# A change to a kernel

A Trainium2 kernel in Tile for eight cores. Each change is traced through the code before it is run; then its result is given, and at the end why.

## The inputs

From the reference program:

~~~python
kernel_name = 'mk_decoder_postln_d1_seqx_r8_ae8476'
~~~

The reference program's inputs, by name, type and shape, before any split over the cores:

~~~text
x: bfloat16 [16, 56, 128]
ctx_1024: bfloat16 [16, 1500, 128]
mask_1x1xSxS2_ff0: bfloat16 [1, 1, 56, 1500]
L0_attn_Wq: bfloat16 [128, 128]
L0_attn_bq: bfloat16 [128]
L0_attn_Wk: bfloat16 [128, 128]
L0_attn_bk: bfloat16 [128]
L0_attn_Wv: bfloat16 [128, 128]
L0_attn_bv: bfloat16 [128]
L0_attn_Wo: bfloat16 [128, 128]
L0_attn_bo: bfloat16 [128]
L0_attn_slopes: bfloat16 [16]
L0_xattn_Wq: bfloat16 [128, 128]
L0_xattn_bq: bfloat16 [128]
L0_xattn_Wk: bfloat16 [128, 128]
L0_xattn_bk: bfloat16 [128]
L0_xattn_Wv: bfloat16 [128, 128]
L0_xattn_bv: bfloat16 [128]
L0_xattn_Wo: bfloat16 [128, 128]
L0_xattn_bo: bfloat16 [128]
L0_ffn_shared_w1: bfloat16 [512, 128]
L0_ffn_shared_b1: bfloat16 [512]
L0_ffn_shared_w2: bfloat16 [128, 512]
L0_ffn_shared_b2: bfloat16 [128]
L0_ffn_router_w: bfloat16 [8, 128]
L0_ffn_router_b: bfloat16 [8]
L0_ffn_spec_w1: bfloat16 [8, 512, 128]
L0_ffn_spec_b1: bfloat16 [8, 512]
L0_ffn_spec_w2: bfloat16 [8, 128, 512]
L0_ffn_spec_b2: bfloat16 [8, 128]
~~~

## The kernel

This version passes the check below.

~~~python
import math
import ml_dtypes
import numpy as np
import concourse.bass as bass
import concourse.tile as tile
from concourse import mybir
BF = mybir.dt.bfloat16
F32 = mybir.dt.float32
AF = mybir.ActivationFunctionType
ALU = mybir.AluOpType
AX = mybir.AxisListType
NB = 2
Q = 56
TOK = NB * Q
D = 128
KT = 12
KP = 125
SK = 1500
NE = 8
FF = 512
REM = 12
EPS = 1e-5
GROUPS = [list(range(8))]
CORES = ("core_a", "core_b", "hbm")
def input_shard_spec():
    return {
        "x": (CORES, None, None),
        "ctx_1024": (CORES, None, None),
        "L0_ffn_spec_w1": (CORES, None, None),
        "L0_ffn_spec_w2": (CORES, None, None),
    }
def _tables():
    p = np.arange(128)
    own = ((p[:, None] % 64) // 8 == np.arange(8)[None, :]).astype(np.float32)
    kpos = np.zeros((128, 64), np.float32)
    lim = np.zeros((128, 2), np.float32)
    for base in (0, 64):
        kpos[base, :Q] = np.arange(Q) - (Q - 1)
        kpos[base + 1, :Q] = np.arange(Q)
        lim[base, 1] = 3e38
        lim[base + 1, 0] = -3e38
    m4 = ((p[:, None] % 32) // 8 == np.arange(4)[None, :]).astype(np.float32)
    bt = np.concatenate([np.eye(128, dtype=np.float32), own, kpos, lim, m4], axis=1)
    return bt.astype(ml_dtypes.bfloat16)
def kernel(tc, ins, outs):
    nc = tc.nc
    PE, DVE, ACT, POOL, SP = nc.tensor, nc.vector, nc.scalar, nc.gpsimd, nc.sync
    ins = {k: v[tuple(slice(None) for _ in v.shape)] for k, v in ins.items()}
    out = outs[0][:, :, :]
    bt_np = _tables()
    bt_d = nc.inline_tensor(bt_np, name="bt_tab")
    NBT = bt_np.shape[1]
    with (
        tc.sbuf_pool(name="cst", bufs=1) as cst,
        tc.sbuf_pool(name="wrk", bufs=1) as wrk,
        tc.sbuf_pool(name="prob", bufs=3) as prob,
        tc.manual_schedule(),
    ):
        psA_cm = tc.psum_pool(name="psA", bufs=8)
        psA = psA_cm.__enter__()
        def bank(name, dtype=F32):
            return psA.tile([128, 512] if dtype == F32 else [128, 1024], dtype, name=name, tag="a", bufs=8)
        bt = cst.tile([128, NBT], BF, name="bt")
        x_sb = cst.tile([TOK, D], BF, name="x_sb")
        w1 = [cst.tile([128, D], BF, name=f"w1_{i}") for i in range(4)]
        w2 = [cst.tile([128, D], BF, name=f"w2_{i}") for i in range(4)]
        ctxT = [cst.tile([128, SK], BF, name=f"ctxT{b}") for b in range(NB)]
        ctxr = cst.tile([NB * REM, D], BF, name="ctxr")
        bcol = [cst.tile([128, 1], BF, name=f"bcol{i}") for i in range(6)]
        sl = cst.tile([128, 8], BF, name="sl")
        msk = cst.tile([Q, SK], BF, name="msk")
        rtw = cst.tile([NE, D], BF, name="rtw")
        shw1 = cst.tile([128, 4, D], BF, name="shw1")
        shw2 = cst.tile([128, FF], BF, name="shw2")
        spw1 = cst.tile([128, 4, D], BF, name="spw1")
        spw2 = cst.tile([128, FF], BF, name="spw2")
        zrow = cst.tile([128, 3, D], BF, name="zrow")
        b2m = cst.tile([128, D], BF, name="b2m")
        b1r = cst.tile([128, D], BF, name="b1r")
        ones = cst.tile([128, 32], BF, name="ones")
        one0 = cst.tile([128, TOK], BF, name="one0")
        epsc = cst.tile([128, 1], F32, name="epsc")
        mhalf = cst.tile([128, 1], F32, name="mhalf")
        xT = wrk.tile([128, NB, 64], BF, name="xT")
        v1 = wrk.tile([128, 16, NB, 9], BF, name="v1")
        combp = wrk.tile([128, 128], BF, name="combp")
        SP.dma_start(out=x_sb[:], in_=ins["x"].rearrange("b q d -> (b q) d"))
        ACT.dma_start(out=bt[:], in_=bt_d[:, :])
        SP.dma_start(out=w1[0][:], in_=ins["L0_attn_Wq"])
        ACT.dma_start(out=w1[1][:], in_=ins["L0_attn_Wk"])
        SP.dma_start_transpose(out=ctxT[0][:, :SK - REM], in_=ins["ctx_1024"][0, :SK - REM])
        ACT.dma_start(out=w1[2][:], in_=ins["L0_attn_Wv"])
        ACT.dma_start(out=w2[1][:], in_=ins["L0_xattn_Wk"])
        ACT.preload_act_table_set("natural_log_exp_and_others")
        ACT.dma_start(out=w1[3][:], in_=ins["L0_attn_Wo"])
        ACT.dma_start(out=w2[2][:], in_=ins["L0_xattn_Wv"])
        SP.dma_start(out=ctxr[:], in_=ins["ctx_1024"][:, SK - REM:])
        SP.dma_start(out=w2[0][:], in_=ins["L0_xattn_Wq"])
        SP.dma_start(out=spw1[:], in_=ins["L0_ffn_spec_w1"][0].rearrange("(c p) d -> p c d", c=4))
        SP.dma_start(out=spw2[:], in_=ins["L0_ffn_spec_w2"][0])
        SP.dma_start(out=msk[:], in_=ins["mask_1x1xSxS2_ff0"][0, 0])
        SP.dma_start_transpose(out=ctxT[1][:, :SK - REM], in_=ins["ctx_1024"][1, :SK - REM])
        SP.dma_start(out=shw1[:], in_=ins["L0_ffn_shared_w1"].rearrange("(c p) d -> p c d", c=4))
        SP.dma_start(out=shw2[:], in_=ins["L0_ffn_shared_w2"])
        SP.dma_start(out=w2[3][:], in_=ins["L0_xattn_Wo"])
        for r in range(2):
            POOL.dma_start(out=sl[64 * r:64 * r + 64, :],
                           in_=ins["L0_attn_slopes"][8 * r:8 * r + 8].unsqueeze(0).to_broadcast([64, 8]))
        for i, n in enumerate(["L0_attn_bq", "L0_attn_bk", "L0_attn_bv", "L0_xattn_bk", "L0_xattn_bq", "L0_xattn_bv"]):
            POOL.dma_start(out=bcol[i][:], in_=ins[n].unsqueeze(1))
        DVE.memset(xT[:], 0.0)
        DVE.memset(v1[:], 0.0)
        for b in range(NB):
            DVE.memset(v1[64 * b:64 * b + Q, :, b, 8:9], 1.0)
        DVE.memset(epsc[:], EPS)
        DVE.memset(one0[:], 0.0)
        DVE.memset(one0[0:1, :], 1.0)
        DVE.memset(zrow[:], 0.0)
        DVE.memset(b1r[:], 0.0)
        DVE.memset(b2m[:], 0.0)
        DVE.memset(combp[:], 0.0)
        DVE.memset(combp[:, 8:9], 1.0)
        DVE.memset(ones[:], 1.0)
        DVE.memset(mhalf[:], -0.5)
        for i, n in enumerate(["L0_attn_bo", "L0_xattn_bo"]):
            POOL.dma_start(out=zrow[0:1, i], in_=ins[n].unsqueeze(0))
        POOL.dma_start(out=b2m[0:8], in_=ins["L0_ffn_spec_b2"])
        POOL.dma_start(out=b2m[8:9], in_=ins["L0_ffn_shared_b2"].unsqueeze(0))
        POOL.dma_start(out=zrow[0:1, 2, :NE], in_=ins["L0_ffn_router_b"].unsqueeze(0))
        POOL.dma_start(out=rtw[:], in_=ins["L0_ffn_router_w"])
        POOL.dma_start(out=b1r[0:4], in_=ins["L0_ffn_shared_b1"].rearrange("(c p) -> c p", c=4))
        POOL.dma_start(out=b1r[4:36], in_=ins["L0_ffn_spec_b1"].rearrange("e (c p) -> (e c) p", c=4))
        o = 0
        ident = bt[:, o:o + 128]; o += 128
        own8 = bt[:, o:o + 8]; o += 8
        kpos = bt[:, o:o + 64]; o += 64
        lim = bt[:, o:o + 2]; o += 2
        m4 = bt[:, o:o + 4]; o += 4
        def ln_stats(r, name):
            st = wrk.tile([TOK, 6], F32, name=name + "_st")
            mv = wrk.tile([TOK, 2], F32, name=name + "_mv")
            DVE.bn_stats(out=st[:], in_=r)
            DVE.bn_aggr(out=mv[:], in_=st[:])
            return mv
        def rstd_act(mv, name):
            rs = wrk.tile([TOK, 1], F32, name=name + "_rs")
            lv = wrk.tile([TOK, 1], F32, name=name + "_lv")
            ACT.activation(out=lv[:], in_=mv[:, 1:2], func=AF.Ln, bias=epsc[:TOK, 0:1])
            ACT.activation(out=rs[:], in_=lv[:], func=AF.Exp, scale=-0.5)
            return rs
        def rstd_pool(mv, name):
            rs = wrk.tile([TOK, 1], F32, name=name + "_rs")
            ve = wrk.tile([TOK, 1], F32, name=name + "_ve")
            DVE.tensor_scalar(out=ve[:], in0=mv[:, 1:2], scalar1=EPS, scalar2=None, op0=ALU.add)
            POOL.tensor_tensor(out=rs[:], in0=ve[:], in1=mhalf[:TOK], op=ALU.pow)
            return rs
        def normalise(mv, rs, r, o):
            DVE.tensor_scalar(out=o, in0=r, scalar1=mv[:, 0:1], scalar2=rs[:, 0:1], op0=ALU.subtract, op1=ALU.mult)
        def w_T(w, name, evict):
            pt = bank(name + "_p", BF)
            PE.transpose(pt[:, :D], w[:], ident)
            t = cst.tile([128, D], BF, name=name)
            evict(t[:], pt[:, :D])
            return t[:]
        def by_dve(o, i):
            DVE.tensor_copy(out=o, in_=i)
        def by_act(o, i):
            ACT.activation(out=o, in_=i, func=AF.Copy)
        def q_scale(qps, bias, name):
            qs = wrk.tile([128, TOK], BF, name=name + "_s")
            DVE.tensor_scalar(out=qs[:], in0=qps, scalar1=bias, scalar2=1.0 / math.sqrt(8.0), op0=ALU.add, op1=ALU.mult)
            return qs
        def q_block(qs, b, name):
            t = wrk.tile([128, 8, Q], BF, name=f"{name}_{b}")
            DVE.tensor_tensor(out=t[:], in0=qs[:, Q * b:Q * b + Q].unsqueeze(1).to_broadcast([128, 8, Q]),
                              in1=own[:], op=ALU.mult)
            return t
        own = cst.tile([128, 8, Q], BF, name="own")
        DVE.tensor_copy(out=own[:], in_=own8.unsqueeze(2).to_broadcast([128, 8, Q]))
        px = bank("px", BF)
        PE.transpose(px[:, :TOK], x_sb[:], ident[:TOK, :TOK])
        DVE.tensor_copy(out=xT[:, :, :Q], in_=px[:, :TOK].rearrange("p (b q) -> p b q", b=NB))
        wqT = w_T(w1[0], "wqT", by_dve)
        wkT = w_T(w1[1], "wkT", by_act)
        pq = bank("pq")
        PE.matmul(pq[:, :128], wqT, xT[:].rearrange("p b q -> p (b q)"), start=True, stop=True)
        pk = bank("pk")
        PE.matmul(pk[:, :128], wkT, xT[:].rearrange("p b q -> p (b q)"), start=True, stop=True)
        wvT = w_T(w1[2], "wvT", by_act)
        kT = wrk.tile([128, NB, 64], BF, name="kT")
        qs1 = wrk.tile([128, NB, Q], BF, name="qs1")
        DVE.tensor_scalar(out=qs1[:], in0=pq[:, :128].rearrange("p (b q) -> p b q", b=NB)[:, :, :Q], scalar1=bcol[0][:, 0:1],
                          scalar2=1.0 / math.sqrt(8.0), op0=ALU.add, op1=ALU.mult)
        ACT.activation(out=kT[:].rearrange("p b q -> p (b q)"), in_=pk[:, :128], func=AF.Identity, bias=bcol[1][:, 0:1])
        qs1f = qs1[:].rearrange("p b q -> p (b q)")
        qb1 = [q_block(qs1f, b, "qb1") for b in range(NB)]
        pv = bank("pv")
        PE.matmul(pv[:, :D], xT[:].rearrange("p b q -> p (b q)"), wvT, start=True, stop=True)
        slc = cst.tile([128, 8], BF, name="slc")
        DVE.tensor_scalar(out=slc[:], in0=sl[:], scalar1=lim[:, 0:1], scalar2=lim[:, 1:2], op0=ALU.max, op1=ALU.min)
        slr = cst.tile([128, 8, Q], BF, name="slr")
        ACT.activation(out=slr[:], in_=slc[:].unsqueeze(2).to_broadcast([128, 8, Q]), func=AF.Copy)
        s1 = [bank(f"s1_{r}") for r in range(2)]
        for b in range(NB):
            for r in range(2):
                PE.matmul(s1[r][64 * b:64 * b + 64, :448], kT[64 * r:64 * r + 64, b],
                          qb1[b][64 * r:64 * r + 64].rearrange("p h q -> p (h q)"), start=True, stop=False)
        for r in range(2):
            for b in range(NB):
                PE.matmul(s1[r][64 * b:64 * b + 64, :448], kpos[64 * r:64 * r + 64, :],
                          slr[64 * r:64 * r + 64].rearrange("p h q -> p (h q)"), start=False, stop=True)
        for b in range(NB):
            (by_act if b else by_dve)(v1[64 * b:64 * b + Q, :, b, 0:8], pv[64 * b:64 * b + Q, :D].rearrange("p (h d) -> p h d", d=8))
        p1 = wrk.tile([128, 2, 8, Q], BF, name="p1")
        for r in range(2):
            ACT.activation(out=p1[:, r].rearrange("p h q -> p (h q)"), in_=s1[r][:, :448], func=AF.Exp)
        wk2T = w_T(w2[1], "wk2T", by_dve)
        woT = w_T(w1[3], "woT", by_dve)
        prx = bank("prx", BF)
        PE.transpose(prx[:, :NB * REM], ctxr[:], ident[:NB * REM, :NB * REM])
        for b in range(NB):
            DVE.tensor_copy(out=ctxT[b][:, SK - REM:], in_=prx[:, REM * b:REM * b + REM])
        k2 = [cst.tile([128, SK], BF, name=f"k2_{b}") for b in range(NB)]
        v2 = [cst.tile([KP, KT, D], BF, name=f"v2_{b}") for b in range(NB)]
        def keys(b, h, evict):
            t = bank(f"pk2_{b}{h}")
            PE.matmul(t[:, :500], wk2T, ctxT[b][:, 500 * h:500 * h + 500], start=True, stop=True)
            if evict == "act":
                ACT.activation(out=k2[b][:, 500 * h:500 * h + 500], in_=t[:, :500], func=AF.Identity, bias=bcol[3][:, 0:1])
            else:
                DVE.tensor_scalar(out=k2[b][:, 500 * h:500 * h + 500], in0=t[:, :500], scalar1=bcol[3][:, 0:1],
                                  scalar2=None, op0=ALU.add)
        def values_in(b, h, t):
            for i in range(4):
                k = 4 * h + i
                PE.matmul(t[:KP, 128 * i:128 * i + 128], ctxT[b][:, KP * k:KP * k + KP], wv2T, start=True, stop=True)
            DVE.tensor_copy(out=v2[b][:, 4 * h:4 * h + 4].rearrange("p t d -> p (t d)"), in_=t[:KP, :])
        keys(0, 0, "dve")
        pn = bank("pn")
        for r in range(2):
            for h in range(8):
                e = 8 * r + h
                PE.matmul(pn[:Q, 18 * e:18 * e + 18], p1[:, r, h], v1[:, e].rearrange("p b n -> p (b n)"), start=True, stop=True)
        pn4 = pn[:Q, :288].rearrange("p (h b n) -> p h b n", h=16, b=NB)
        rd1 = wrk.tile([Q, 16, NB], F32, name="rd1")
        DVE.reciprocal(out=rd1[:], in_=pn4[:, :, :, 8])
        on1 = wrk.tile([Q, NB, 16, 8], BF, name="on1")
        DVE.tensor_tensor(out=on1[:].rearrange("p b h d -> p h b d"), in0=pn4[:, :, :, 0:8],
                          in1=rd1[:].unsqueeze(3).to_broadcast([Q, 16, NB, 8]), op=ALU.mult)
        for h in range(1, 3):
            keys(0, h, "act")
        pot = bank("pot", BF)
        for b in range(NB):
            PE.transpose(pot[:, Q * b:Q * b + Q], on1[:, b].rearrange("p h d -> p (h d)"), ident[:Q, :Q])
        oT = wrk.tile([128, TOK], BF, name="oT")
        DVE.tensor_scalar(out=oT[:], in0=pot[:, :TOK], scalar1=bcol[2][:, 0:1], scalar2=None, op0=ALU.add)
        po1 = bank("po1")
        PE.matmul(po1[:TOK, :D], one0[:], zrow[:, 0], start=True, stop=False)
        PE.matmul(po1[:TOK, :D], oT[:], woT, start=False, stop=True)
        r1 = wrk.tile([TOK, D], F32, name="r1")
        DVE.tensor_tensor(out=r1[:], in0=po1[:TOK, :D], in1=x_sb[:], op=ALU.add)
        mv1 = ln_stats(r1[:], "ln1")
        rs1 = rstd_act(mv1, "ln1")
        wv2T = w_T(w2[2], "wv2T", by_dve)
        wq2T = w_T(w2[0], "wq2T", by_dve)
        pm = bank("pm", BF)
        for t in range(KT):
            PE.transpose(pm[:KP, 64 * t:64 * t + Q], msk[:, KP * t:KP * t + KP], ident[:Q, :Q])
        em = cst.tile([KP, KT, Q], BF, name="em")
        ACT.activation(out=em[:], in_=pm[:KP, :768].rearrange("p (t q) -> p t q", t=KT)[:, :, :Q], func=AF.Exp)
        for h in range(3):
            keys(1, h, "act")
        x1b = wrk.tile([TOK, D], BF, name="x1b")
        normalise(mv1, rs1, r1[:], x1b[:])
        x1 = wrk.tile([TOK, D], F32, name="x1")
        px1 = bank("px1", BF)
        PE.transpose(px1[:, :TOK], x1b[:], ident[:TOK, :TOK])
        x1T = wrk.tile([128, TOK], BF, name="x1T")
        DVE.tensor_copy(out=x1T[:], in_=px1[:, :TOK])
        pq2 = bank("pq2")
        PE.matmul(pq2[:, :TOK], wq2T, x1T[:], start=True, stop=True)
        qs2 = q_scale(pq2[:, :TOK], bcol[4][:, 0:1], "qb2")
        qb2 = [q_block(qs2, 0, "qb2")]
        for h in range(3):
            values_in(0, h, bank(f"pv2_{h}"))
        own_w = cst.tile([128, 2 * FF], BF, name="own_w")
        sh_w = cst.tile([128, 2 * FF], BF, name="sh_w")
        all_w = cst.tile([128, NE, 2 * FF], BF, name="all_w")
        ally = wrk.tile([TOK, 8, D], BF, name="ally")
        DVE.tensor_copy(out=all_w[0:1, 0, 0:1], in_=ctxT[0][0:1, 0:1])
        DVE.tensor_copy(out=all_w[0:1, 0, 0:1], in_=ctxT[1][0:1, 0:1])
        cc_cm = tc.collective(replica_groups=GROUPS, shared_outs=[all_w[:], ally[:]], sems=2)
        cc = cc_cm.__enter__()
        recv_w, recv_y = cc.sems
        def expert_T(a, c2, dst, nm):
            pt = bank("pt_" + nm, BF)
            for c in range(4):
                PE.transpose(pt[:, 128 * c:128 * c + 128], a[:, c], ident)
                PE.transpose(pt[:, FF + 128 * c:FF + 128 * c + 128], c2[:, 128 * c:128 * c + 128], ident)
            DVE.tensor_copy(out=dst[:], in_=pt[:])
        expert_T(spw1, spw2, own_w, "sp")
        inc_w = cc.remote_dma_broadcast_einops(all_w[:], own_w[:], remote_sem=recv_w, repeat="R p f -> S p R f")
        expert_T(shw1, shw2, sh_w, "sh")
        prt = bank("prt", BF)
        PE.transpose(prt[:, :NE], rtw[:], ident[:NE, :NE])
        rtT = cst.tile([128, NE], BF, name="rtT")
        DVE.tensor_copy(out=rtT[:], in_=prt[:, :NE])
        wo2T = w_T(w2[3], "wo2T", by_dve)
        m4f = cst.tile([128, 4], F32, name="m4f")
        DVE.tensor_copy(out=m4f[:], in_=m4)
        w2m = cst.tile([128, 4, D], BF, name="w2m")
        for j in range(4):
            POOL.tensor_scalar(out=w2m[:, j], in0=wo2T, scalar1=m4f[:, j:j + 1], scalar2=1.0, op0=ALU.mult, op1=ALU.mult)
        bv2 = cst.tile([128, TOK], BF, name="bv2")
        POOL.tensor_copy(out=bv2[:], in_=bcol[5][:].to_broadcast([128, TOK]))
        band = cst.tile([128, 36, TOK], BF, name="band")
        for g in range(9):
            POOL.tensor_copy(out=band[:, 4 * g:4 * g + 4],
                             in_=ident[:, 4 * g:4 * g + 4].unsqueeze(2).to_broadcast([128, 4, TOK]))
        psA_cm.__exit__(None, None, None)
        psX_cm = tc.psum_pool(name="psX", bufs=1, reuse_waits="tile")
        psX = psX_cm.__enter__()
        un2 = wrk.tile([128, 4, NB, Q], BF, name="un2")
        NG = NB * 8
        probs, accs = {}, {}
        def scores(g):
            s2 = psX.tile([128, 3, 512], F32, name=f"s2_{g}", tag="sc", bufs=2)
            for k in range(3):
                u = 3 * g + k
                b, t, r = u // 24, (u % 24) // 2, u % 2
                PE.matmul(s2[:KP, k, :448], k2[b][64 * r:64 * r + 64, KP * t:KP * t + KP],
                          qb2[b][64 * r:64 * r + 64].rearrange("p h q -> p (h q)"), start=True, stop=True)
            p2 = prob.tile([KP, 3, 448], BF, name="p2")
            ACT.activation(out=p2[:], in_=s2[:KP, :, :448], func=AF.Exp)
            p3 = prob.tile([KP, 3, 448], BF, name="p3", bufs=5)
            k = 0
            while k < 3:
                u = 3 * g + k
                t = (u % 24) // 2
                n = 2 if (u % 2 == 0 and k < 2) else 1
                DVE.tensor_tensor(out=p3[:, k:k + n].rearrange("p r (h q) -> p (r h) q", q=Q),
                                  in0=p2[:, k:k + n].rearrange("p r (h q) -> p (r h) q", q=Q),
                                  in1=em[:, t].unsqueeze(1).to_broadcast([KP, 8 * n, Q]), op=ALU.mult)
                k += n
            probs[g] = p3
        def pv_tile(b, t):
            if t == 0:
                accs[b] = psX.tile([128, 512], F32, name=f"a2_{b}", tag="sm", bufs=2)
            acc = accs[b]
            us = [24 * b + 2 * t + r for r in range(2)]
            ps = [probs[u // 3][:, u % 3] for u in us]
            for i in range(2):
                for g in range(4):
                    cs = slice((g % 2) * 224, (g % 2) * 224 + 224)
                    lhs = v2[b][:, t, 32 * g:32 * g + 32] if i == 0 else ones[:KP, :32]
                    PE.matmul(acc[32 * g:32 * g + 32, 224 * i:224 * i + 224], lhs, ps[g // 2][:, cs],
                              start=(t == 0 and i == 0), stop=(t == KT - 1), skip_group_check=True)
        def after(j):
            if j == 0:
                qb2.append(q_block(qs2, 1, "qb2"))
                normalise(mv1, rs1, r1[:], x1[:])
            if j < 3:
                values_in(1, j, psX.tile([128, 512], F32, name=f"pv3_{j}", tag="sm", bufs=2))
        rd2 = [wrk.tile([128, 224], F32, name=f"rd2_{b}") for b in range(NB)]
        def scale_rows(b):
            DVE.tensor_tensor(out=un2[:, :, b], in0=accs[b][:, 0:224].rearrange("p (j q) -> p j q", j=4),
                              in1=rd2[b][:].rearrange("p (j q) -> p j q", j=4), op=ALU.mult)
        for j in range(NG // 2):
            scores(2 * j)
            after(j)
            scores(2 * j + 1)
            if j > 0:
                for i in range(3):
                    u = 3 * (j - 1) + i
                    pv_tile(u // KT, u % KT)
            if j >= 5 and j < 7:
                for c in range(2 * (j - 5), 2 * (j - 5) + 2):
                    DVE.reciprocal(out=rd2[0][:, 56 * c:56 * c + 56], in_=accs[0][:, 224 + 56 * c:224 + 56 * c + 56])
                if j == 6:
                    scale_rows(0)
        for i in range(3):
            u = 3 * (NG // 2 - 1) + i
            pv_tile(u // KT, u % KT)
        ld2 = wrk.tile([128, 224], F32, name="ld2")
        ACT.activation(out=ld2[:], in_=accs[1][:, 224:448], func=AF.Ln)
        ACT.activation(out=rd2[1][:], in_=ld2[:], func=AF.Exp, scale=-1.0)
        scale_rows(1)
        po2 = psX.tile([128, 512], F32, name="po2", tag="sm", bufs=2)
        PE.matmul(po2[:TOK, :D], one0[:], zrow[:, 1], start=True, stop=False)
        PE.matmul(po2[:TOK, :D], bv2[:], wo2T, start=False, stop=False)
        for j in range(4):
            PE.matmul(po2[:TOK, :D], un2[:, j].rearrange("p b q -> p (b q)"), w2m[:, j], start=False, stop=(j == 3))
        r2 = wrk.tile([TOK, D], F32, name="r2")
        DVE.tensor_tensor(out=r2[:], in0=po2[:TOK, :D], in1=x1[:], op=ALU.add)
        mv2 = ln_stats(r2[:], "ln2")
        rs2 = rstd_act(mv2, "ln2")
        ACT.preload_act_table(AF.Gelu_apprx_tanh)
        psX_cm.__exit__(None, None, None)
        psF_cm = tc.psum_pool(name="psF", bufs=1, reuse_waits="tile")
        psF = psF_cm.__enter__()
        def small(name, dtype=F32):
            return psF.tile([128, 512] if dtype == F32 else [128, 1024], dtype, name=name, tag="sm", bufs=2)
        groups = [[0], [1, 2], [3, 4], [5, 6], [7], [8]]
        hp = {}
        def h_bias(k):
            hp[k] = psF.tile([128, 2, 512], F32, name=f"ph{k}", tag="h", bufs=3)
            for i, e in enumerate(groups[k]):
                PE.matmul(hp[k][:, i, :448], b1r[:], band[:, 4 * e:4 * e + 4].rearrange("p c t -> p (c t)"),
                          start=True, stop=False, skip_group_check=True)
        def weights(e):
            return sh_w[:] if e == 0 else all_w[:, e - 1]
        def expert_h(k):
            n = len(groups[k])
            for i, e in enumerate(groups[k]):
                for c in range(4):
                    PE.matmul(hp[k][:, i, TOK * c:TOK * c + TOK], weights(e)[:, 128 * c:128 * c + 128], x2T[:, 0],
                              start=False, stop=(c == 3), skip_group_check=True)
            hg = wrk.tile([128, 2, 4, TOK], BF, name="hg", bufs=4)
            ACT.activation(out=hg[:, :n].rearrange("p n c t -> p n (c t)"), in_=hp[k][:, :n, :448], func=AF.Gelu_apprx_tanh)
            return hg
        def expert_y(k, hg):
            py = small(f"py{k}")
            for i, e in enumerate(groups[k]):
                ys = py[:TOK, D * i:D * i + D]
                for c in range(4):
                    PE.matmul(ys, hg[:, i, c], weights(e)[:, FF + 128 * c:FF + 128 * c + 128],
                              start=(c == 0), stop=(c == 3 and e > 0))
                if e == 0:
                    PE.matmul(ys, combT[:], b2m[:], start=False, stop=True)
            for i, e in enumerate(groups[k]):
                ys = py[:TOK, D * i:D * i + D]
                if e == 0:
                    DVE.tensor_tensor(out=accm[:], in0=ys, in1=x2[:], op=ALU.add)
                else:
                    DVE.scalar_tensor_tensor(out=accm[:], in0=ys, scalar=comb[:, e - 1:e], in1=accm[:],
                                             op0=ALU.mult, op1=ALU.add)
        for k in range(3):
            h_bias(k)
        x2b = wrk.tile([TOK, D], BF, name="x2b")
        normalise(mv2, rs2, r2[:], x2b[:])
        px2 = small("px2", BF)
        PE.transpose(px2[:, :TOK], x2b[:], ident[:TOK, :TOK])
        x2T = wrk.tile([128, 2, TOK], BF, name="x2T")
        DVE.tensor_copy(out=x2T[:, 0], in_=px2[:, :TOK])
        x2 = wrk.tile([TOK, D], F32, name="x2")
        normalise(mv2, rs2, r2[:], x2[:])
        x2l = wrk.tile([TOK, D], BF, name="x2l")
        DVE.tensor_tensor(out=x2l[:], in0=x2[:], in1=x2b[:], op=ALU.subtract)
        hgs = {0: expert_h(0)}
        cc.wait_inc(recv_w, inc_w, acquire=[all_w[:]])
        px3 = small("px3", BF)
        PE.transpose(px3[:, :TOK], x2l[:], ident[:TOK, :TOK])
        DVE.tensor_copy(out=x2T[:, 1], in_=px3[:, :TOK])
        hgs[1] = expert_h(1)
        plg = small("plg")
        PE.matmul(plg[:TOK, :NE], one0[:], zrow[:, 2, :NE], start=True, stop=False)
        for i in range(2):
            PE.matmul(plg[:TOK, :NE], x2T[:, i], rtT[:], start=False, stop=(i == 1))
        lg = wrk.tile([TOK, NE], F32, name="lg")
        DVE.tensor_copy(out=lg[:], in_=plg[:TOK, :NE])
        top = wrk.tile([TOK, 8], F32, name="top")
        DVE.max(out=top[:], in_=lg[:])
        hm = wrk.tile([TOK, 1], F32, name="hm")
        DVE.tensor_scalar(out=hm[:], in0=top[:, 0:1], scalar1=top[:, 1:2], scalar2=-0.5, op0=ALU.add, op1=ALU.mult)
        th = wrk.tile([TOK, NE], F32, name="th")
        ACT.activation(out=th[:], in_=lg[:], func=AF.Tanh, bias=hm[:, 0:1])
        DVE.memset(top[:, 2:8], 3e38)
        rep = wrk.tile([TOK, NE], F32, name="rep")
        DVE.match_replace(out=rep[:], in_to_replace=top[:], in_values=lg[:], imm_value=3e38)
        selm = wrk.tile([TOK, NE], F32, name="selm")
        DVE.tensor_scalar(out=selm[:], in0=rep[:], scalar1=3e38, scalar2=0.5, op0=ALU.is_equal, op1=ALU.mult)
        comb = wrk.tile([TOK, NE], F32, name="comb")
        DVE.scalar_tensor_tensor(out=comb[:], in0=th[:], scalar=1.0, in1=selm[:], op0=ALU.add, op1=ALU.mult)
        DVE.tensor_copy(out=combp[:TOK, 0:NE], in_=comb[:])
        hgs[2] = expert_h(2)
        h_bias(3)
        pct = small("pct", BF)
        PE.transpose(pct[:, :TOK], combp[:TOK], ident[:TOK, :TOK])
        combT = wrk.tile([128, TOK], BF, name="combT")
        DVE.tensor_copy(out=combT[:], in_=pct[:, :TOK])
        accm = wrk.tile([TOK, D], F32, name="accm")
        hgs[3] = expert_h(3)
        expert_y(0, hgs[0])
        expert_y(1, hgs[1])
        h_bias(4)
        hgs[4] = expert_h(4)
        expert_y(2, hgs[2])
        h_bias(5)
        hgs[5] = expert_h(5)
        for k in range(3, 6):
            expert_y(k, hgs[k])
        mv3 = ln_stats(accm[:], "ln3")
        rs3 = rstd_pool(mv3, "ln3")
        yb = wrk.tile([TOK, D], BF, name="yb")
        normalise(mv3, rs3, accm[:], yb[:])
        inc_y = cc.remote_dma_broadcast_einops(ally[:], yb[:], remote_sem=recv_y, repeat="R p f -> S p R f")
        cc.wait_inc(recv_y, inc_y, acquire=[ally[:]])
        cc_cm.__exit__(None, None, None)
        SP.dma_start(out=out.rearrange("b q d -> (b q) d").rearrange("(r t) d -> t r d", r=8), in_=ally[:])
        psF_cm.__exit__(None, None, None)
~~~

## The check

Each version is built for the chip and then run in the instruction-level simulator with its race detector on. The run must end, and the outputs must be finite and agree with the reference within bounds. A version can fail by a data race, a semaphore race, a deadlock, NaN or inf, wrong values, a read of memory that it has not written, or a refusal by the build. The simulator fills memory that was never written with NaN and refuses most reads of bytes that still belong to an earlier tile. Tile gives a tile its slot at its first write; tiles of one tag take their slots in the order in which the code first writes them, while other ready work may be reordered; a deadlock over slots is found when the kernel is built. The race detector takes semaphore waits and drains, with what follows from them, as order. Queue order serves between TensorE's matmuls and transposes, except in the row-tile case below; on another engine it does not order a compute instruction's write after an earlier compute instruction's read, whatever the distance. It also counts as data races, when nothing orders them, two engines on one PSUM bank and 32-partition quadrant, reads included; two matmuls from different row tiles of one tiling mode into one bank and quadrant; and two Pool instructions in which different Q7 cores both read or both write the same 16 partitions, the cores being counted from each operand's start partition. A wait on an engine's compute instruction covers its earlier compute instructions. Most reads of SBUF or PSUM bytes last written under another tensor's name are refused, padding included.

## Change 1, to the kernel above

~~~diff
--- before.py
+++ after.py
@@ -40,7 +40,8 @@
         lim[base, 1] = 3e38
         lim[base + 1, 0] = -3e38
     m4 = ((p[:, None] % 32) // 8 == np.arange(4)[None, :]).astype(np.float32)
-    bt = np.concatenate([np.eye(128, dtype=np.float32), own, kpos, lim, m4], axis=1)
+    eq = (p[:, None] % 64 == np.arange(Q)[None, :]).astype(np.float32)
+    bt = np.concatenate([np.eye(128, dtype=np.float32), own, kpos, lim, m4, eq], axis=1)
     return bt.astype(ml_dtypes.bfloat16)
 def kernel(tc, ins, outs):
     nc = tc.nc
@@ -69,6 +70,7 @@
         bcol = [cst.tile([128, 1], BF, name=f"bcol{i}") for i in range(6)]
         sl = cst.tile([128, 8], BF, name="sl")
         msk = cst.tile([Q, SK], BF, name="msk")
+        mskt = cst.tile([128, 2 * KP], BF, name="mskt")
         rtw = cst.tile([NE, D], BF, name="rtw")
         shw1 = cst.tile([128, 4, D], BF, name="shw1")
         shw2 = cst.tile([128, FF], BF, name="shw2")
@@ -88,26 +90,34 @@
         ACT.dma_start(out=bt[:], in_=bt_d[:, :])
         SP.dma_start(out=w1[0][:], in_=ins["L0_attn_Wq"])
         ACT.dma_start(out=w1[1][:], in_=ins["L0_attn_Wk"])
+        ACT.preload_act_table_set("natural_log_exp_and_others")
+        SP.dma_start(out=w1[2][:], in_=ins["L0_attn_Wv"])
+        SP.dma_start(out=w2[1][:], in_=ins["L0_xattn_Wk"])
         SP.dma_start_transpose(out=ctxT[0][:, :SK - REM], in_=ins["ctx_1024"][0, :SK - REM])
-        ACT.dma_start(out=w1[2][:], in_=ins["L0_attn_Wv"])
-        ACT.dma_start(out=w2[1][:], in_=ins["L0_xattn_Wk"])
-        ACT.preload_act_table_set("natural_log_exp_and_others")
         ACT.dma_start(out=w1[3][:], in_=ins["L0_attn_Wo"])
         ACT.dma_start(out=w2[2][:], in_=ins["L0_xattn_Wv"])
         SP.dma_start(out=ctxr[:], in_=ins["ctx_1024"][:, SK - REM:])
         SP.dma_start(out=w2[0][:], in_=ins["L0_xattn_Wq"])
+        SP.dma_start(out=msk[:], in_=ins["mask_1x1xSxS2_ff0"][0, 0])
+        SP.dma_start_transpose(out=ctxT[1][:, :SK - REM], in_=ins["ctx_1024"][1, :SK - REM])
         SP.dma_start(out=spw1[:], in_=ins["L0_ffn_spec_w1"][0].rearrange("(c p) d -> p c d", c=4))
         SP.dma_start(out=spw2[:], in_=ins["L0_ffn_spec_w2"][0])
-        SP.dma_start(out=msk[:], in_=ins["mask_1x1xSxS2_ff0"][0, 0])
-        SP.dma_start_transpose(out=ctxT[1][:, :SK - REM], in_=ins["ctx_1024"][1, :SK - REM])
         SP.dma_start(out=shw1[:], in_=ins["L0_ffn_shared_w1"].rearrange("(c p) d -> p c d", c=4))
         SP.dma_start(out=shw2[:], in_=ins["L0_ffn_shared_w2"])
         SP.dma_start(out=w2[3][:], in_=ins["L0_xattn_Wo"])
         for r in range(2):
+            SP.dma_start(out=mskt[64 * r:64 * r + Q], in_=ins["mask_1x1xSxS2_ff0"][0, 0, :, SK - 2 * KP:])
+        def bias_col(i, n):
+            POOL.dma_start(out=bcol[i][:], in_=ins[n].unsqueeze(1))
+        bias_col(0, "L0_attn_bq")
+        bias_col(1, "L0_attn_bk")
+        for r in range(2):
             POOL.dma_start(out=sl[64 * r:64 * r + 64, :],
                            in_=ins["L0_attn_slopes"][8 * r:8 * r + 8].unsqueeze(0).to_broadcast([64, 8]))
-        for i, n in enumerate(["L0_attn_bq", "L0_attn_bk", "L0_attn_bv", "L0_xattn_bk", "L0_xattn_bq", "L0_xattn_bv"]):
-            POOL.dma_start(out=bcol[i][:], in_=ins[n].unsqueeze(1))
+        bias_col(3, "L0_xattn_bk")
+        bias_col(2, "L0_attn_bv")
+        bias_col(4, "L0_xattn_bq")
+        bias_col(5, "L0_xattn_bv")
         DVE.memset(xT[:], 0.0)
         DVE.memset(v1[:], 0.0)
         for b in range(NB):
@@ -136,6 +146,7 @@
         kpos = bt[:, o:o + 64]; o += 64
         lim = bt[:, o:o + 2]; o += 2
         m4 = bt[:, o:o + 4]; o += 4
+        eq = bt[:, o:o + Q]; o += Q
         def ln_stats(r, name):
             st = wrk.tile([TOK, 6], F32, name=name + "_st")
             mv = wrk.tile([TOK, 2], F32, name=name + "_mv")
@@ -176,50 +187,6 @@
                               in1=own[:], op=ALU.mult)
             return t
         own = cst.tile([128, 8, Q], BF, name="own")
-        DVE.tensor_copy(out=own[:], in_=own8.unsqueeze(2).to_broadcast([128, 8, Q]))
-        px = bank("px", BF)
-        PE.transpose(px[:, :TOK], x_sb[:], ident[:TOK, :TOK])
-        DVE.tensor_copy(out=xT[:, :, :Q], in_=px[:, :TOK].rearrange("p (b q) -> p b q", b=NB))
-        wqT = w_T(w1[0], "wqT", by_dve)
-        wkT = w_T(w1[1], "wkT", by_act)
-        pq = bank("pq")
-        PE.matmul(pq[:, :128], wqT, xT[:].rearrange("p b q -> p (b q)"), start=True, stop=True)
-        pk = bank("pk")
-        PE.matmul(pk[:, :128], wkT, xT[:].rearrange("p b q -> p (b q)"), start=True, stop=True)
-        wvT = w_T(w1[2], "wvT", by_act)
-        kT = wrk.tile([128, NB, 64], BF, name="kT")
-        qs1 = wrk.tile([128, NB, Q], BF, name="qs1")
-        DVE.tensor_scalar(out=qs1[:], in0=pq[:, :128].rearrange("p (b q) -> p b q", b=NB)[:, :, :Q], scalar1=bcol[0][:, 0:1],
-                          scalar2=1.0 / math.sqrt(8.0), op0=ALU.add, op1=ALU.mult)
-        ACT.activation(out=kT[:].rearrange("p b q -> p (b q)"), in_=pk[:, :128], func=AF.Identity, bias=bcol[1][:, 0:1])
-        qs1f = qs1[:].rearrange("p b q -> p (b q)")
-        qb1 = [q_block(qs1f, b, "qb1") for b in range(NB)]
-        pv = bank("pv")
-        PE.matmul(pv[:, :D], xT[:].rearrange("p b q -> p (b q)"), wvT, start=True, stop=True)
-        slc = cst.tile([128, 8], BF, name="slc")
-        DVE.tensor_scalar(out=slc[:], in0=sl[:], scalar1=lim[:, 0:1], scalar2=lim[:, 1:2], op0=ALU.max, op1=ALU.min)
-        slr = cst.tile([128, 8, Q], BF, name="slr")
-        ACT.activation(out=slr[:], in_=slc[:].unsqueeze(2).to_broadcast([128, 8, Q]), func=AF.Copy)
-        s1 = [bank(f"s1_{r}") for r in range(2)]
-        for b in range(NB):
-            for r in range(2):
-                PE.matmul(s1[r][64 * b:64 * b + 64, :448], kT[64 * r:64 * r + 64, b],
-                          qb1[b][64 * r:64 * r + 64].rearrange("p h q -> p (h q)"), start=True, stop=False)
-        for r in range(2):
-            for b in range(NB):
-                PE.matmul(s1[r][64 * b:64 * b + 64, :448], kpos[64 * r:64 * r + 64, :],
-                          slr[64 * r:64 * r + 64].rearrange("p h q -> p (h q)"), start=False, stop=True)
-        for b in range(NB):
-            (by_act if b else by_dve)(v1[64 * b:64 * b + Q, :, b, 0:8], pv[64 * b:64 * b + Q, :D].rearrange("p (h d) -> p h d", d=8))
-        p1 = wrk.tile([128, 2, 8, Q], BF, name="p1")
-        for r in range(2):
-            ACT.activation(out=p1[:, r].rearrange("p h q -> p (h q)"), in_=s1[r][:, :448], func=AF.Exp)
-        wk2T = w_T(w2[1], "wk2T", by_dve)
-        woT = w_T(w1[3], "woT", by_dve)
-        prx = bank("prx", BF)
-        PE.transpose(prx[:, :NB * REM], ctxr[:], ident[:NB * REM, :NB * REM])
-        for b in range(NB):
-            DVE.tensor_copy(out=ctxT[b][:, SK - REM:], in_=prx[:, REM * b:REM * b + REM])
         k2 = [cst.tile([128, SK], BF, name=f"k2_{b}") for b in range(NB)]
         v2 = [cst.tile([KP, KT, D], BF, name=f"v2_{b}") for b in range(NB)]
         def keys(b, h, evict):
@@ -230,46 +197,95 @@
             else:
                 DVE.tensor_scalar(out=k2[b][:, 500 * h:500 * h + 500], in0=t[:, :500], scalar1=bcol[3][:, 0:1],
                                   scalar2=None, op0=ALU.add)
-        def values_in(b, h, t):
+        def values_mm(b, h, t):
             for i in range(4):
                 k = 4 * h + i
                 PE.matmul(t[:KP, 128 * i:128 * i + 128], ctxT[b][:, KP * k:KP * k + KP], wv2T, start=True, stop=True)
+        def values_out(b, h, t):
             DVE.tensor_copy(out=v2[b][:, 4 * h:4 * h + 4].rearrange("p t d -> p (t d)"), in_=t[:KP, :])
-        keys(0, 0, "dve")
+        px = bank("px", BF)
+        PE.transpose(px[:, :TOK], x_sb[:], ident[:TOK, :TOK])
+        DVE.tensor_copy(out=xT[:, :, :Q], in_=px[:, :TOK].rearrange("p (b q) -> p b q", b=NB))
+        wqT = w_T(w1[0], "wqT", by_dve)
+        DVE.tensor_copy(out=own[:], in_=own8.unsqueeze(2).to_broadcast([128, 8, Q]))
+        wkT = w_T(w1[1], "wkT", by_act)
+        pq = bank("pq")
+        PE.matmul(pq[:, :128], wqT, xT[:].rearrange("p b q -> p (b q)"), start=True, stop=True)
+        pk = bank("pk")
+        PE.matmul(pk[:, :128], wkT, xT[:].rearrange("p b q -> p (b q)"), start=True, stop=True)
+        kT = wrk.tile([128, NB, 64], BF, name="kT")
+        qs1 = wrk.tile([128, NB, Q], BF, name="qs1")
+        DVE.tensor_scalar(out=qs1[:], in0=pq[:, :128].rearrange("p (b q) -> p b q", b=NB)[:, :, :Q], scalar1=bcol[0][:, 0:1],
+                          scalar2=1.0 / math.sqrt(8.0), op0=ALU.add, op1=ALU.mult)
+        ACT.activation(out=kT[:].rearrange("p b q -> p (b q)"), in_=pk[:, :128], func=AF.Identity, bias=bcol[1][:, 0:1])
+        qs1f = qs1[:].rearrange("p b q -> p (b q)")
+        qb1 = [q_block(qs1f, b, "qb1") for b in range(NB)]
+        slc = cst.tile([128, 8], BF, name="slc")
+        POOL.tensor_scalar(out=slc[:], in0=sl[:], scalar1=lim[:, 0:1], scalar2=lim[:, 1:2], op0=ALU.max, op1=ALU.min)
+        slr = cst.tile([128, 8, Q], BF, name="slr")
+        ACT.activation(out=slr[:], in_=slc[:].unsqueeze(2).to_broadcast([128, 8, Q]), func=AF.Copy)
+        wvT = w_T(w1[2], "wvT", by_act)
+        s1 = [bank(f"s1_{r}") for r in range(2)]
+        for b in range(NB):
+            for r in range(2):
+                PE.matmul(s1[r][64 * b:64 * b + 64, :448], kT[64 * r:64 * r + 64, b],
+                          qb1[b][64 * r:64 * r + 64].rearrange("p h q -> p (h q)"), start=True, stop=False)
+        for r in range(2):
+            for b in range(NB):
+                PE.matmul(s1[r][64 * b:64 * b + 64, :448], kpos[64 * r:64 * r + 64, :],
+                          slr[64 * r:64 * r + 64].rearrange("p h q -> p (h q)"), start=False, stop=True)
+        pv = bank("pv")
+        PE.matmul(pv[:, :D], xT[:].rearrange("p b q -> p (b q)"), wvT, start=True, stop=True)
+        for b in range(NB):
+            DVE.tensor_copy(out=v1[64 * b:64 * b + Q, :, b, 0:8], in_=pv[64 * b:64 * b + Q, :D].rearrange("p (h d) -> p h d", d=8))
+        p1 = wrk.tile([128, 2, 8, Q], BF, name="p1")
+        for r in range(2):
+            ACT.activation(out=p1[:, r].rearrange("p h q -> p (h q)"), in_=s1[r][:, :448], func=AF.Exp)
+        wk2T = w_T(w2[1], "wk2T", by_dve)
+        woT = w_T(w1[3], "woT", by_dve)
+        prx = bank("prx", BF)
+        PE.transpose(prx[:, :NB * REM], ctxr[:], ident[:NB * REM, :NB * REM])
+        wv2T = w_T(w2[2], "wv2T", by_dve)
+        keys(0, 0, "act")
         pn = bank("pn")
-        for r in range(2):
+        def pn_half(r):
             for h in range(8):
                 e = 8 * r + h
                 PE.matmul(pn[:Q, 18 * e:18 * e + 18], p1[:, r, h], v1[:, e].rearrange("p b n -> p (b n)"), start=True, stop=True)
+        pn_half(0)
+        pn_half(1)
+        wq2T = w_T(w2[0], "wq2T", by_dve)
+        keys(0, 1, "act")
+        for b in range(NB):
+            DVE.tensor_copy(out=ctxT[b][:, SK - REM:], in_=prx[:, REM * b:REM * b + REM])
         pn4 = pn[:Q, :288].rearrange("p (h b n) -> p h b n", h=16, b=NB)
         rd1 = wrk.tile([Q, 16, NB], F32, name="rd1")
         DVE.reciprocal(out=rd1[:], in_=pn4[:, :, :, 8])
         on1 = wrk.tile([Q, NB, 16, 8], BF, name="on1")
         DVE.tensor_tensor(out=on1[:].rearrange("p b h d -> p h b d"), in0=pn4[:, :, :, 0:8],
                           in1=rd1[:].unsqueeze(3).to_broadcast([Q, 16, NB, 8]), op=ALU.mult)
-        for h in range(1, 3):
-            keys(0, h, "act")
+        keys(0, 2, "act")
+        po1 = bank("po1")
+        PE.matmul(po1[:TOK, :D], one0[:], zrow[:, 0], start=True, stop=False)
         pot = bank("pot", BF)
         for b in range(NB):
             PE.transpose(pot[:, Q * b:Q * b + Q], on1[:, b].rearrange("p h d -> p (h d)"), ident[:Q, :Q])
+        tv = [bank(f"pv2_{h}") for h in range(2)]
+        values_mm(0, 0, tv[0])
         oT = wrk.tile([128, TOK], BF, name="oT")
         DVE.tensor_scalar(out=oT[:], in0=pot[:, :TOK], scalar1=bcol[2][:, 0:1], scalar2=None, op0=ALU.add)
-        po1 = bank("po1")
-        PE.matmul(po1[:TOK, :D], one0[:], zrow[:, 0], start=True, stop=False)
         PE.matmul(po1[:TOK, :D], oT[:], woT, start=False, stop=True)
         r1 = wrk.tile([TOK, D], F32, name="r1")
         DVE.tensor_tensor(out=r1[:], in0=po1[:TOK, :D], in1=x_sb[:], op=ALU.add)
         mv1 = ln_stats(r1[:], "ln1")
         rs1 = rstd_act(mv1, "ln1")
-        wv2T = w_T(w2[2], "wv2T", by_dve)
-        wq2T = w_T(w2[0], "wq2T", by_dve)
+        values_out(0, 0, tv[0])
         pm = bank("pm", BF)
         for t in range(KT):
             PE.transpose(pm[:KP, 64 * t:64 * t + Q], msk[:, KP * t:KP * t + KP], ident[:Q, :Q])
         em = cst.tile([KP, KT, Q], BF, name="em")
         ACT.activation(out=em[:], in_=pm[:KP, :768].rearrange("p (t q) -> p t q", t=KT)[:, :, :Q], func=AF.Exp)
-        for h in range(3):
-            keys(1, h, "act")
+        values_mm(0, 1, tv[1])
         x1b = wrk.tile([TOK, D], BF, name="x1b")
         normalise(mv1, rs1, r1[:], x1b[:])
         x1 = wrk.tile([TOK, D], F32, name="x1")
@@ -281,42 +297,9 @@
         PE.matmul(pq2[:, :TOK], wq2T, x1T[:], start=True, stop=True)
         qs2 = q_scale(pq2[:, :TOK], bcol[4][:, 0:1], "qb2")
         qb2 = [q_block(qs2, 0, "qb2")]
-        for h in range(3):
-            values_in(0, h, bank(f"pv2_{h}"))
-        own_w = cst.tile([128, 2 * FF], BF, name="own_w")
-        sh_w = cst.tile([128, 2 * FF], BF, name="sh_w")
-        all_w = cst.tile([128, NE, 2 * FF], BF, name="all_w")
-        ally = wrk.tile([TOK, 8, D], BF, name="ally")
-        DVE.tensor_copy(out=all_w[0:1, 0, 0:1], in_=ctxT[0][0:1, 0:1])
-        DVE.tensor_copy(out=all_w[0:1, 0, 0:1], in_=ctxT[1][0:1, 0:1])
-        cc_cm = tc.collective(replica_groups=GROUPS, shared_outs=[all_w[:], ally[:]], sems=2)
-        cc = cc_cm.__enter__()
-        recv_w, recv_y = cc.sems
-        def expert_T(a, c2, dst, nm):
-            pt = bank("pt_" + nm, BF)
-            for c in range(4):
-                PE.transpose(pt[:, 128 * c:128 * c + 128], a[:, c], ident)
-                PE.transpose(pt[:, FF + 128 * c:FF + 128 * c + 128], c2[:, 128 * c:128 * c + 128], ident)
-            DVE.tensor_copy(out=dst[:], in_=pt[:])
-        expert_T(spw1, spw2, own_w, "sp")
-        inc_w = cc.remote_dma_broadcast_einops(all_w[:], own_w[:], remote_sem=recv_w, repeat="R p f -> S p R f")
-        expert_T(shw1, shw2, sh_w, "sh")
-        prt = bank("prt", BF)
-        PE.transpose(prt[:, :NE], rtw[:], ident[:NE, :NE])
-        rtT = cst.tile([128, NE], BF, name="rtT")
-        DVE.tensor_copy(out=rtT[:], in_=prt[:, :NE])
-        wo2T = w_T(w2[3], "wo2T", by_dve)
-        m4f = cst.tile([128, 4], F32, name="m4f")
-        DVE.tensor_copy(out=m4f[:], in_=m4)
-        w2m = cst.tile([128, 4, D], BF, name="w2m")
-        for j in range(4):
-            POOL.tensor_scalar(out=w2m[:, j], in0=wo2T, scalar1=m4f[:, j:j + 1], scalar2=1.0, op0=ALU.mult, op1=ALU.mult)
-        bv2 = cst.tile([128, TOK], BF, name="bv2")
-        POOL.tensor_copy(out=bv2[:], in_=bcol[5][:].to_broadcast([128, TOK]))
-        band = cst.tile([128, 36, TOK], BF, name="band")
-        for g in range(9):
-            POOL.tensor_copy(out=band[:, 4 * g:4 * g + 4],
-                             in_=ident[:, 4 * g:4 * g + 4].unsqueeze(2).to_broadcast([128, 4, TOK]))
+        keys(1, 0, "act")
+        keys(1, 1, "act")
+        values_out(0, 1, tv[1])
         psA_cm.__exit__(None, None, None)
         psX_cm = tc.psum_pool(name="psX", bufs=1, reuse_waits="tile")
         psX = psX_cm.__enter__()
@@ -325,14 +308,21 @@
         probs, accs = {}, {}
         def scores(g):
             s2 = psX.tile([128, 3, 512], F32, name=f"s2_{g}", tag="sc", bufs=2)
+            folded = g == NG - 1
             for k in range(3):
                 u = 3 * g + k
                 b, t, r = u // 24, (u % 24) // 2, u % 2
+                if folded:
+                    PE.matmul(s2[:KP, k, :448], mskc[64 * r:64 * r + Q, KP * (t - KT + 2):KP * (t - KT + 2) + KP],
+                              eqr[64 * r:64 * r + Q].rearrange("p h q -> p (h q)"), start=True, stop=False)
                 PE.matmul(s2[:KP, k, :448], k2[b][64 * r:64 * r + 64, KP * t:KP * t + KP],
-                          qb2[b][64 * r:64 * r + 64].rearrange("p h q -> p (h q)"), start=True, stop=True)
-            p2 = prob.tile([KP, 3, 448], BF, name="p2")
+                          qb2[b][64 * r:64 * r + 64].rearrange("p h q -> p (h q)"), start=not folded, stop=True)
+            p2 = prob.tile([KP, 3, 448], BF, name="p2", bufs=6)
             ACT.activation(out=p2[:], in_=s2[:KP, :, :448], func=AF.Exp)
-            p3 = prob.tile([KP, 3, 448], BF, name="p3", bufs=5)
+            if folded:
+                probs[g] = p2
+                return
+            p3 = prob.tile([KP, 3, 448], BF, name="p3", bufs=7)
             k = 0
             while k < 3:
                 u = 3 * g + k
@@ -355,36 +345,101 @@
                     lhs = v2[b][:, t, 32 * g:32 * g + 32] if i == 0 else ones[:KP, :32]
                     PE.matmul(acc[32 * g:32 * g + 32, 224 * i:224 * i + 224], lhs, ps[g // 2][:, cs],
                               start=(t == 0 and i == 0), stop=(t == KT - 1), skip_group_check=True)
-        def after(j):
-            if j == 0:
+        own_w = cst.tile([128, 2 * FF], BF, name="own_w")
+        sh_w = cst.tile([128, 2 * FF], BF, name="sh_w")
+        all_w = cst.tile([128, NE, 2 * FF], BF, name="all_w")
+        ally = wrk.tile([TOK, 8, D], BF, name="ally")
+        DVE.tensor_copy(out=all_w[0:1, 0, 0:1], in_=ctxT[0][0:1, 0:1])
+        DVE.tensor_copy(out=all_w[0:1, 0, 0:1], in_=ctxT[1][0:1, 0:1])
+        cc_cm = tc.collective(replica_groups=GROUPS, shared_outs=[all_w[:], ally[:]], sems=2)
+        cc = cc_cm.__enter__()
+        recv_w, recv_y = cc.sems
+        late = {}
+        def spare(name, dtype=F32):
+            return psX.tile([128, 512] if dtype == F32 else [128, 1024], dtype, name=name, tag="sm", bufs=2)
+        def expert_T(a, c2, dst, nm):
+            pt = spare("pt_" + nm, BF)
+            for c in range(4):
+                PE.transpose(pt[:, 128 * c:128 * c + 128], a[:, c], ident)
+                PE.transpose(pt[:, FF + 128 * c:FF + 128 * c + 128], c2[:, 128 * c:128 * c + 128], ident)
+            DVE.tensor_copy(out=dst[:], in_=pt[:])
+        def late_values(b, h):
+            t = spare(f"pvl_{b}{h}")
+            values_mm(b, h, t)
+            values_out(b, h, t)
+        def late_keys(b, h):
+            t = spare(f"pkl_{b}{h}")
+            PE.matmul(t[:, :500], wk2T, ctxT[b][:, 500 * h:500 * h + 500], start=True, stop=True)
+            DVE.tensor_scalar(out=k2[b][:, 500 * h:500 * h + 500], in0=t[:, :500], scalar1=bcol[3][:, 0:1],
+                              scalar2=None, op0=ALU.add)
+        def small_weights():
+            pt = spare("pt_w", BF)
+            PE.transpose(pt[:, :NE], rtw[:], ident[:NE, :NE])
+            PE.transpose(pt[:, 128:256], w2[3][:], ident)
+            late["w"] = t = cst.tile([128, 256], BF, name="rt_wo2")
+            DVE.tensor_copy(out=t[:, :NE], in_=pt[:, :NE])
+            DVE.tensor_copy(out=t[:, 128:], in_=pt[:, 128:256])
+            m4f = cst.tile([128, 4], F32, name="m4f")
+            DVE.tensor_copy(out=m4f[:], in_=m4)
+            late["wm"] = w2m = cst.tile([128, 4, D], BF, name="w2m")
+            for j in range(4):
+                POOL.tensor_scalar(out=w2m[:, j], in0=t[:, 128:], scalar1=m4f[:, j:j + 1], scalar2=1.0,
+                                   op0=ALU.mult, op1=ALU.mult)
+        bv2 = cst.tile([128, TOK], BF, name="bv2")
+        POOL.tensor_copy(out=bv2[:], in_=bcol[5][:].to_broadcast([128, TOK]))
+        eqr = cst.tile([128, 8, Q], BF, name="eqr")
+        POOL.tensor_copy(out=eqr[:], in_=eq.unsqueeze(1).to_broadcast([128, 8, Q]))
+        band = cst.tile([128, 36, TOK], BF, name="band")
+        mskc = cst.tile([128, 2 * KP], BF, name="mskc")
+        def after(g):
+            if g == 0:
+                late_values(0, 2)
+            elif g == 1:
+                expert_T(spw1, spw2, own_w, "sp")
+                late["inc_w"] = cc.remote_dma_broadcast_einops(all_w[:], own_w[:], remote_sem=recv_w,
+                                                               repeat="R p f -> S p R f")
+                for e in range(9):
+                    POOL.tensor_copy(out=band[:, 4 * e:4 * e + 4],
+                                     in_=ident[:, 4 * e:4 * e + 4].unsqueeze(2).to_broadcast([128, 4, TOK]))
+            elif g == 2:
                 qb2.append(q_block(qs2, 1, "qb2"))
+                late_keys(1, 2)
+            elif g in (3, 4, 5):
+                late_values(1, g - 3)
+            elif g == 6:
+                small_weights()
                 normalise(mv1, rs1, r1[:], x1[:])
-            if j < 3:
-                values_in(1, j, psX.tile([128, 512], F32, name=f"pv3_{j}", tag="sm", bufs=2))
+            elif g == 7:
+                expert_T(shw1, shw2, sh_w, "sh")
+            elif g == 12:
+                for r in range(2):
+                    DVE.tensor_scalar(out=mskc[64 * r:64 * r + Q], in0=mskt[64 * r:64 * r + Q], scalar1=-3e38,
+                                      scalar2=None, op0=ALU.max)
         rd2 = [wrk.tile([128, 224], F32, name=f"rd2_{b}") for b in range(NB)]
         def scale_rows(b):
             DVE.tensor_tensor(out=un2[:, :, b], in0=accs[b][:, 0:224].rearrange("p (j q) -> p j q", j=4),
                               in1=rd2[b][:].rearrange("p (j q) -> p j q", j=4), op=ALU.mult)
-        for j in range(NG // 2):
-            scores(2 * j)
-            after(j)
-            scores(2 * j + 1)
-            if j > 0:
+        scores(0)
+        scores(1)
+        for g in range(NG):
+            after(g)
+            if g % 2 == 1:
                 for i in range(3):
-                    u = 3 * (j - 1) + i
+                    u = 3 * (g // 2) + i
                     pv_tile(u // KT, u % KT)
-            if j >= 5 and j < 7:
-                for c in range(2 * (j - 5), 2 * (j - 5) + 2):
-                    DVE.reciprocal(out=rd2[0][:, 56 * c:56 * c + 56], in_=accs[0][:, 224 + 56 * c:224 + 56 * c + 56])
-                if j == 6:
+            if 8 <= g < 12:
+                c = g - 8
+                DVE.reciprocal(out=rd2[0][:, 56 * c:56 * c + 56], in_=accs[0][:, 224 + 56 * c:224 + 56 * c + 56])
+                if g == 11:
                     scale_rows(0)
-        for i in range(3):
-            u = 3 * (NG // 2 - 1) + i
-            pv_tile(u // KT, u % KT)
+            if g + 2 < NG:
+                scores(g + 2)
         ld2 = wrk.tile([128, 224], F32, name="ld2")
         ACT.activation(out=ld2[:], in_=accs[1][:, 224:448], func=AF.Ln)
         ACT.activation(out=rd2[1][:], in_=ld2[:], func=AF.Exp, scale=-1.0)
         scale_rows(1)
+        wo2T, rtT, w2m = late["w"][:, 128:], late["w"][:, :NE], late["wm"]
+        inc_w = late["inc_w"]
         po2 = psX.tile([128, 512], F32, name="po2", tag="sm", bufs=2)
         PE.matmul(po2[:TOK, :D], one0[:], zrow[:, 1], start=True, stop=False)
         PE.matmul(po2[:TOK, :D], bv2[:], wo2T, start=False, stop=False)
@@ -455,7 +510,7 @@
         plg = small("plg")
         PE.matmul(plg[:TOK, :NE], one0[:], zrow[:, 2, :NE], start=True, stop=False)
         for i in range(2):
-            PE.matmul(plg[:TOK, :NE], x2T[:, i], rtT[:], start=False, stop=(i == 1))
+            PE.matmul(plg[:TOK, :NE], x2T[:, i], rtT, start=False, stop=(i == 1))
         lg = wrk.tile([TOK, NE], F32, name="lg")
         DVE.tensor_copy(out=lg[:], in_=plg[:TOK, :NE])
         top = wrk.tile([TOK, 8], F32, name="top")
~~~

### Trace

1. The hunks in order.
 - `_tables`, `eq = bt[...]`: 56 more columns in `bt`, 262 in all.
 - `mskt` [128, 250]: two DMAs, into rows 0–55 and 64–119.
 - DMA queues: order altered; `w1[2]` and `w2[1]` go from ACT to SP. Bias columns are reordered on POOL.
 - Phase 1 is rewritten: `slc` moves from DVE to POOL, `values_in` is split, and the psA order (tag "a", 8 slots) changes.
 - `scores`: group 15 adds the mask by matmul, and its `p2` becomes the probability tile. `p2` has 6 slots, `p3` 7.
 - The collective entry, expert transposes and late keys/values move after psX opens and use tag "sm" (2 slots).
 - The main loop runs per g with scores two ahead. `rtT`, `wo2T` and `w2m` come from `late`.

2. Table offsets: 128+8+64+2+4 = 206, then 56 gives 262. `eq` is concatenated last and sliced last. `NBT` follows `bt_np.shape[1]`. Closed.

3. Queues. Both transposes stay on SP, so there is one transposing stream. Do remote writes stay apart from them? `DVE.tensor_copy(out=all_w[0:1, 0, 0:1], in_=ctxT[0][0:1, 0:1])` and its `ctxT[1]` twin still precede `cc_cm.__enter__()` and read the transposed bytes. The protection moved together with the entry.

4. psA in first-write order: px, wqT, wkT, pq, pk, wvT, s1_0, s1_1, pv(9), wk2T, woT, prx(12), wv2T, pk2_00(14), pn, wq2T, pk2_01, pk2_02, po1(19), pot(20), pv2_0, pm(22), pv2_1, px1, pq2, pk2_10, pk2_11(27). Does any of them wait for a reader queued behind it?
 - px, eight places before pv, is released by the `xT` copy.
 - s1_0, eight places before pn, is released by the Exp into `p1`.
 - prx, eight places before pot, is released by the two `ctxT[b][:, SK - REM:]` copies. DVE reaches those after the `wq2T` eviction, whose transpose precedes pot on PE.
 - pk2_00, eight places before pm, is read by ACT. pn, eight before pv2_1, is read by the `on1` multiply. po1, eight before pk2_11, is read by `r1`.
 Every release depends only on earlier PE work. `tv` reserves nothing at the tile() call, and pv2_1 is first written after pm. No cycle.

5. Keys. `keys(0, 2)` reads ctxT columns 1000–1499; the tail 1488–1499 is written by the DVE copies above it in program order. `keys(0, 0)` and `keys(0, 1)` stop at 999. `wv2T` is made before `values_mm(0, 0, ...)`. Closed.

6. `POOL.tensor_scalar(out=slc[:], in0=sl[:], scalar1=lim[:, 0:1], scalar2=lim[:, 1:2], ...)`. All operands are SBUF, on 128 partitions from 0, so each Q7 core keeps its own 16. Is a bf16 pointer scalar legal here? The Trainium skill's VectorE page says the Vector engine converts a [P, 1] scalar of any 1/2/4-byte dtype and that two such scalars must share one; here they do. It does not say the same for GpSimd. The other POOL `tensor_scalar` takes `m4f`, an F32 copy of bf16 `m4`, while DVE takes bf16 `bcol` directly. That copy hints at an fp32 need on POOL, but no printed line states one. This stays open as a real refusal risk. Values and order are sound: POOL writes `slc`, and ACT reads it for `slr`.

7. The folded group, g=15: u=45,46,47 gives b=1, t=10,11,11, r=1,0,1. Column start `KP * (t - KT + 2)` is 0,125,125; `mskt` begins at key 1250 = 125·10. The product sums mask[p,key]·eq[p,q] over 56 rows, giving mask[q,key], as wanted in [key, (h q)].
 - Rows 56–63 and 120–127 of `mskt` and `mskc` are never written; every access is `64 * r:64 * r + Q`, so none is read.
 - `op0=ALU.max` with -3e38 keeps the mask finite in bf16 (limit about 3.39e38), so 0·mask is no NaN and exp gives 0.
 - Each k is 512 fp32, one bank. Both matmuls of a bank start at the same 64·r row position and write 125 partitions, with `start=True` and then `start=not folded` = False. The second accumulates on exactly the written columns. K=56 and K=64 both occupy the two row groups from 64·r, so no second row tile enters a bank.
 - `mskc` is written at g=12; `scores(15)` is issued at g=13. `eqr` is written by POOL before the loop. Inputs and outputs on DVE start in equal quadrants.

8. Main loop.
 - Prologue: scores 0 and 1. g=0: pvl_02, then scores(2). g=1: pt_sp, then pv u=0..2, using score units 0..5, groups 0 and 1, both present.
 - g=7: pv u=9..11 ends accs[0]; v2[0] t=8..11 came at g=0.
 - g=6 issues scores(8), the first with b=1: `qb2[1]` and k2[1] columns 1000–1499 came at g=2, the others before the loop.
 - g=9: u=12 starts a2_1; v2[1] came at g=3..5.
 - g=15: u=21..23 uses groups 14 and 15; group 15 is the `p2` tile [KP, 3, 448], the same shape as `p3`.

9. "sm" slots: pvl_02, pt_sp, a2_0 (held until `scale_rows(0)` at g=11), then pkl_12, pvl_10, pvl_11, pvl_12, pt_w, pt_sh one after another in the other slot, then a2_1 at g=9, po2 last. Would a strict rotation make pvl_10 wait for a2_0? Under strict rotation the passing code's order pv3_0, pv3_1, a2_0, pv3_2, a2_1 would give a2_1 the slot of a2_0, still read later, and hang; slots therefore come from the free ones. Each transient is released by its own DVE copy. po2 takes a2_0's slot. PSUM: 6+2 = 8 banks.

10. prob slots. `p2` of groups 0 to 14 is freed by its DVE multiply. `p3` of groups 0 and 1 is freed at g=1, while the eighth `p3` is written by `scores(7)` at g=5. No cycle. Growth is 5·2688 B plus under 2 KiB, far from the limit since the large tiles total near 100 KiB.

11. `late`: `t[:, :NE]` and `t[:, 128:]` are written by DVE at g=6; columns 8–127 are never read. `w2m` on POOL reads `t[:, 128:]` after DVE wrote it. `rtT` is now an access pattern, and `x2T[:, i], rtT` drops its `[:]`. `inc_w` is set at g=1 and read after the loop. `x1` is written at g=6, before `r2`.

12. The reciprocal of accs[0] runs at g=8..11, after its last matmul at g=7; a2_1 is another bank. Ln on accs[1] and the Exp on `ld2` follow g=15. No same-bank pair is left without a tracked dependency.

13. Weighing: slots, data order and the mask fold close. The riskiest new access is the partial-row `mskc` read, closed by the matching `64 * r:64 * r + Q` slices. The remaining doubt is the bf16 pointer scalar on POOL, which would be a build refusal; no printed rule forbids it. The forecast is a pass, with refusal as the alternative.

Verdict before the run: it passes the check (chance of passing: 68 in 100).

### Result

The version passed the check.

## Why change 1 passed

A near version read memory that it had not written, or went out of bounds:

~~~text
concourse.bass_interp.WorkerFailure: Worker process crashed during simulation: 1 (exit code 1), 2 (exit code 1), 3 (exit code 1), 4 (exit code 1), 5 (exit code 1), 6 (exit code 1), 7 (exit code 1), 8 (exit code 1)
Worker 1 raised RuntimeError: Attempt to read data for sbuf tensor rd2_0_384 (id: 85) accessed memory that's partially uninitialized
(The other workers' errors are in this exception's `raised`, and on stderr.)
~~~

From that version to this one:

~~~diff
--- before.py
+++ after.py
@@ -428,9 +428,9 @@
                     u = 3 * (g // 2) + i
                     pv_tile(u // KT, u % KT)
+            if 8 <= g < 12:
+                c = g - 8
+                DVE.reciprocal(out=rd2[0][:, 56 * c:56 * c + 56], in_=accs[0][:, 224 + 56 * c:224 + 56 * c + 56])
                 if g == 11:
                     scale_rows(0)
-            if 8 <= g < 10 + 2:
-                c = g - 8
-                DVE.reciprocal(out=rd2[0][:, 56 * c:56 * c + 56], in_=accs[0][:, 224 + 56 * c:224 + 56 * c + 56])
             if g + 2 < NG:
                 scores(g + 2)
~~~

The easiest place to break is the normalisation of the first batch, which the change spreads over four loop trips. `scale_rows(0)` multiplies by the whole of `rd2[0]`, 224 columns, while each trip writes only 56 of them: c = 0, 1, 2, 3 at g = 8, 9, 10, 11. The last piece, columns 168 to 223, is written at g = 11, the trip that also calls `scale_rows(0)`. In the passing version `if 8 <= g < 12:` holds the reciprocal first and `if g == 11:` after it, so all four pieces exist before the read.

In the near version `if g == 11:` sits under the odd-g block of `pv_tile` calls, above the reciprocal. At g = 11 it runs with only columns 0 to 167 written. The message fits: "sbuf tensor rd2_0_384" is "partially uninitialized", and `rd2_0` is the tile that `scale_rows(0)` reads as `in1`. Dependencies follow the order in which the code writes the accesses, so a write that comes later in the code cannot be waited for by an earlier read. The rule that refuses the read comes from the check: memory that was never written is filled with NaN, and a version can fail by a read of memory that it has not written.

The accumulator side also holds: `accs[0]` gets its last matmuls at g = 7, before the first reciprocal.

The trace in hindsight. The forecast was right. Step 12 decided the place nearest to breaking, but only half: it puts the reciprocal at g=8..11 after the last matmul at g=7, and does not say that the fourth piece precedes `scale_rows(0)` within g = 11. Step 9 only names that call as the release of a2_0.

Step 7 would be false in "K=56 and K=64 both occupy the two row groups from 64·r, so no second row tile enters a bank" only if the groups differ; recounted, rows 64·r to 64·r+55 and to 64·r+63 both span two 32-row groups, so it stands. Step 10 is false in "under 2 KiB": per partition `mskt` and `mskc` take 500 B each, `eqr` 896 and the new columns of `bt` 112, and `rt_wo2` takes 512 B where `rtT` and `wo2T` took 272, which is 2248 B of growth; the conclusion that the limit is far holds. 

Step 6's doubt, a bf16 pointer scalar on Pool, is settled by the build accepting it; the chip is not run.

To carry over. When a reduction or reciprocal is split into pieces over loop trips and a later call reads the whole tile, check on the last trip that the final piece is written above that read in the code.
